# A change to a kernel

A Trainium2 kernel in Tile for eight cores. Each change is traced through the code before it is run; then its result is given, and at the end why.

## The inputs

From the reference program:

~~~python
kernel_name = 'mk_decoder_postln_d1_seqx_r8_9d1c9c'
~~~

The reference program's inputs, by name, type and shape, before any split over the cores:

~~~text
x: bfloat16 [4, 256, 512]
ctx_4096: bfloat16 [4, 1601, 512]
mask_1x1xSxS2_ff0: bfloat16 [1, 1, 256, 1601]
L0_attn_w_gate: bfloat16 [1376, 512]
L0_attn_w_up: bfloat16 [1376, 512]
L0_attn_w_down: bfloat16 [512, 1376]
L0_xattn_Wq: bfloat16 [4096, 512]
L0_xattn_Wk: bfloat16 [1024, 512]
L0_xattn_Wv: bfloat16 [1024, 512]
L0_xattn_Wo: bfloat16 [512, 4096]
L0_xattn_q_norm_w: bfloat16 [128]
L0_xattn_k_norm_w: bfloat16 [128]
L0_ffn_route_w: bfloat16 [8, 512]
L0_ffn_A: bfloat16 [8, 16, 512]
L0_ffn_Bw: bfloat16 [8, 512, 16]
~~~

## The kernel

This version passes the check below.

~~~python
from contextlib import ExitStack
from concourse import mybir
import concourse.bass as bass
from concourse.masks import make_identity
from concourse.replica_groups import get_cc_xor_peer_info, get_dma_mask_from_physical
from concourse.libnrt import logical_to_physical_core_id, PhysicalAddress
AF = mybir.ActivationFunctionType
ALU = mybir.AluOpType
BF = mybir.dt.bfloat16
F32 = mybir.dt.float32
CORES = [list(range(8))]
I = 1376
KEEP = I - I // 2
NKT = 13
NK = 1601
EPS = 1e-5
VW = 130
def input_shard_spec():
    pair = ("core_a", "core_b")
    return {
        "x": (pair, "hbm", None),
        "ctx_4096": (pair, None, None),
        "L0_xattn_Wq": ("hbm", None),
        "L0_xattn_Wk": ("hbm", None),
        "L0_xattn_Wv": ("hbm", None),
        "L0_xattn_Wo": (None, "hbm"),
    }
def kernel(tc, ins, outs):
    nc = tc.nc
    ET = mybir.EngineType
    with ExitStack() as es:
        sb = es.enter_context(tc.tile_pool(name="sb", bufs=1))
        wk2 = es.enter_context(tc.tile_pool(name="wk2", bufs=2))
        psS = es.enter_context(tc.tile_pool(name="psS", bufs=3, space=bass.MemoryType.PSUM))
        psO = es.enter_context(tc.tile_pool(name="psO", bufs=2, space=bass.MemoryType.PSUM))
        psM = es.enter_context(tc.tile_pool(name="psM", bufs=3, space=bass.MemoryType.PSUM))
        hbm = nc.sync.partition_id() % 2
        es.enter_context(tc.manual_schedule(engines={ET.PE, ET.Activation, ET.DVE, ET.Pool, ET.SP}))
        x_nat = sb.tile([128, 512], BF, name="x_nat")
        xT = sb.tile([128, 4, 128], BF, name="xT")
        wgT = sb.tile([128, 4, I], BF, name="wgT", tag="big0")
        wuT = sb.tile([128, 4, I], BF, name="wuT", tag="big1")
        wdT = sb.tile([128, 11, 512], BF, name="wdT", tag="wdwo")
        wkT = sb.tile([128, 4, 512], BF, name="wkT")
        wvT = sb.tile([128, 4, 512], BF, name="wvT")
        cT = sb.tile([128, 4, 1664], BF, name="cT")
        wqT = sb.tile([128, 4, 2048], BF, name="wqT")
        aT = sb.tile([128, 4, 128], BF, name="aT")
        rw_nat = sb.tile([8, 512], BF, name="rw_nat")
        bw_nat = sb.tile([128, 4, 8, 16], BF, name="bw_nat")
        qw = sb.tile([128, 1], BF, name="qw")
        kw = sb.tile([128, 1], BF, name="kw")
        mk_nat = sb.tile([128, 2, NK], BF, name="mk_nat", tag="mo")
        em_all = sb.tile([128, 4096], BF, name="em_all")
        em_nat = em_all[:, 0:2 * NKT * 128].rearrange("p (t k) -> p t k", t=2)
        emT = sb.tile([128, 2, NKT, 128], BF, name="emT")
        ld = nc.sync
        ctx = ins["ctx_4096"]
        wd = ins["L0_attn_w_down"]
        wq = ins["L0_xattn_Wq"]
        msk = ins["mask_1x1xSxS2_ff0"][0, 0]
        quarters = [(0, 352), (352, 704), (704, 1040), (1040, I)]
        kchunks = [(0, 256), (256, 512), (512, 1024), (1024, 1536), (1536, 1664)]
        wk = ins["L0_xattn_Wk"]
        ld.dma_start_transpose(out=wkT[:, :, 0:128], in_=wk[0:128])
        ld.dma_start_transpose(out=cT[:, :, 0:256], in_=ctx[0, 0:256, :])
        ld.dma_start_transpose(out=wkT[:, :, 128:512], in_=wk[128:512])
        ld.dma_start_transpose(out=cT[:, :, 256:512], in_=ctx[0, 256:512, :])
        ld.dma_start_transpose(out=xT[:], in_=ins["x"][0])
        for c0, c1 in quarters:
            ld.dma_start_transpose(out=wgT[:, :, c0:c1], in_=ins["L0_attn_w_gate"][c0:c1])
        ld.dma_start_transpose(out=cT[:, :, 512:1024], in_=ctx[0, 512:1024, :])
        ld.dma_start_transpose(out=wuT[:], in_=ins["L0_attn_w_up"][:, :])
        ld.dma_start_transpose(out=cT[:, :, 1024:1536], in_=ctx[0, 1024:1536, :])
        ld.dma_start_transpose(out=cT[:, :, 1536:1664], in_=ctx[0, NK - 128:NK, :])
        ld.dma_start_transpose(out=wvT[:], in_=ins["L0_xattn_Wv"][:, :])
        ld.dma_start(out=mk_nat[:, 0, :], in_=msk[bass.ds(hbm * 128, 128), :])
        ld.dma_start(out=mk_nat[:, 1, :], in_=msk[bass.ds(128 - hbm * 128, 128), :])
        ld.dma_start_transpose(out=wdT[:, 0:10, :], in_=wd[:, 0:1280])
        ld.dma_start_transpose(out=wdT[:, 10:11, :], in_=wd[:, I - 128:I])
        ld.dma_start(out=x_nat[:], in_=ins["x"][0])
        ld.dma_start_transpose(out=wqT[:, :, 0:1024], in_=wq[0:1024])
        ld.dma_start(out=qw[:], in_=ins["L0_xattn_q_norm_w"].rearrange("(p o) -> p o", o=1))
        ld.dma_start(out=kw[:], in_=ins["L0_xattn_k_norm_w"].rearrange("(p o) -> p o", o=1))
        warm = sb.tile([128, 512], BF, name="warm", tag="r")
        nc.vector.memset(warm[:], 0.0)
        ident = sb.tile([128, 128], BF, name="ident")
        make_identity(nc, ident[:])
        ones = sb.tile([128, 1], BF, name="ones")
        nc.gpsimd.memset(ones[:], 1.0)
        epsb = sb.tile([128, 1], F32, name="epsb")
        nc.gpsimd.memset(epsb[:], EPS)
        iota8 = sb.tile([128, 8], F32, name="iota8")
        for j in range(8):
            nc.gpsimd.memset(iota8[:, j:j + 1], float(j))
        NR = 10
        pw = sb.tile([128, NR + 2], F32, name="pw")
        for r in range(NR + 2):
            nc.gpsimd.memset(pw[:, r:r + 1], 2.0 ** (-r) / I)
        vaug = sb.tile([128, NKT, 4, VW], BF, name="vaug")
        nc.gpsimd.memset(vaug[:, :, :, 128:129], 1.0)
        nc.gpsimd.memset(em_nat[:, :, 1536:1599], 0.0)
        nc.gpsimd.memset(em_all[:, 2 * NKT * 128:4096], 0.0)
        kT = [sb.tile([128, 1664], BF, name=f"kT{g}") for g in range(4)]
        rk = sb.tile([128, 4, NKT], F32, name="rk")
        pend = []
        ssp = psO.tile([128, 512], F32, name="op", tag="o")
        def kgroup(g, c):
            c0, c1 = kchunks[c]
            kp = psS.tile([128, 512], F32, name="kp", tag="s")
            for k in range(4):
                nc.tensor.matmul(kp[:, 0:c1 - c0], lhsT=wkT[:, k, g * 128:(g + 1) * 128], rhs=cT[:, k, c0:c1], start=(k == 0), stop=(k == 3))
            nc.scalar.copy(out=kT[g][:, c0:c1], in_=kp[:, 0:c1 - c0])
        def ksq(g, c):
            c0, c1 = kchunks[c]
            sq = wk2.tile([128, 512], BF, name="sq", bufs=4)
            nc.gpsimd.tensor_tensor(out=sq[:, 0:c1 - c0], in0=kT[g][:, c0:c1], in1=kT[g][:, c0:c1], op=ALU.mult)
            pend.append((g, c, sq))
        def ssgroup():
            g, c, sq = pend.pop(0)
            c0, c1 = kchunks[c]
            for i in range((c1 - c0) // 128):
                kt = c0 // 128 + i
                nc.tensor.matmul(ssp[:, g * NKT + kt:g * NKT + kt + 1], lhsT=sq[:, i * 128:(i + 1) * 128], rhs=ones[:], start=True, stop=True)
        def vgroup(kt, eng):
            vp = psS.tile([128, 512], F32, name="vp", tag="s")
            for k in range(4):
                nc.tensor.matmul(vp[:], lhsT=cT[:, k, kt * 128:(kt + 1) * 128], rhs=wvT[:, k, :], start=(k == 0), stop=(k == 3))
            eng(out=vaug[:, kt, :, 0:128], in_=vp[:].rearrange("p (g d) -> p g d", g=4))
        for _ in range(9):
            wp = psS.tile([128, 512], F32, name="wp", tag="s")
            nc.tensor.matmul(wp[:], lhsT=warm[:, 0:128], rhs=warm[:], start=True, stop=True)
        nc.scalar.preload_act_table(AF.Silu)
        for g in range(4):
            kgroup(g, 0)
            ksq(g, 0)
        s = sb.tile([128, I], F32, name="s")
        a = sb.tile([128, I], F32, name="a")
        ab = sb.tile([128, I], BF, name="ab", tag="ab")
        asum = sb.tile([128, 5], F32, name="asum")
        for ci, (c0, c1) in enumerate(quarters):
            if ci % 2 == 0:
                for g in (ci, ci + 1):
                    kgroup(g, 1)
                    ksq(g, 1)
            hp = psM.tile([128, 512], F32, name="hp", tag="m")
            for k in range(4):
                nc.tensor.matmul(hp[:, 0:c1 - c0], lhsT=xT[:, k, :], rhs=wgT[:, k, c0:c1], start=(k == 0), stop=(k == 3))
            nc.scalar.activation(s[:, c0:c1], hp[:, 0:c1 - c0], AF.Silu)
            nc.scalar.activation(a[:, c0:c1], s[:, c0:c1], AF.Abs, accum_out=asum[:, ci:ci + 1])
            nc.vector.tensor_copy(out=ab[:, c0:c1], in_=a[:, c0:c1])
        nc.scalar.preload_act_table_set("natural_log_exp_and_others")
        u = sb.tile([128, I], F32, name="u", tag="u")
        su = sb.tile([128, I], F32, name="su")
        nc.vector.reduce_sum(out=asum[:, 4:5], in_=asum[:, 0:4], axis=mybir.AxisListType.X)
        dl = sb.tile([128, NR + 2], F32, name="dl")
        nc.vector.tensor_scalar(out=dl[:], in0=pw[:], scalar1=asum[:, 4:5], scalar2=None, op0=ALU.mult)
        thr = sb.tile([128, NR + 2], F32, name="thr")
        cnt = sb.tile([128, NR + 2], F32, name="cnt")
        sg = sb.tile([128, NR + 2], F32, name="sg")
        junk = sb.tile([128, I], BF, name="junk")
        for r in range(NR):
            cur = dl[:, 0:1] if r == 0 else thr[:, r:r + 1]
            nc.vector.tensor_scalar(out=junk[:], in0=ab[:], scalar1=cur, scalar2=0.0, op0=ALU.is_gt, op1=ALU.add, accum_out=cnt[:, r:r + 1])
            nc.vector.tensor_scalar(out=sg[:, r:r + 1], in0=cnt[:, r:r + 1], scalar1=KEEP + 0.5, scalar2=-0.5, op0=ALU.is_gt, op1=ALU.add)
            nc.vector.scalar_tensor_tensor(out=thr[:, r + 1:r + 2], in0=sg[:, r:r + 1], scalar=dl[:, r:r + 1], in1=cur, op0=ALU.mult, op1=ALU.add)
        hi = sb.tile([128, 2], F32, name="hi")
        nc.vector.scalar_tensor_tensor(out=hi[:, 0:1], in0=thr[:, NR:NR + 1], scalar=1.0 + 1.01 * 2.0 ** -8, in1=dl[:, NR:NR + 1], op0=ALU.mult, op1=ALU.add)
        nc.vector.tensor_scalar(out=hi[:, 1:2], in0=hi[:, 0:1], scalar1=-1.0, scalar2=None, op0=ALU.mult)
        def ugroup(ci):
            c0, c1 = [(0, 512), (512, 1024), (1024, I)][ci]
            up = psM.tile([128, 512], F32, name="up", tag="m")
            for k in range(4):
                nc.tensor.matmul(up[:, 0:c1 - c0], lhsT=xT[:, k, :], rhs=wuT[:, k, c0:c1], start=(k == 0), stop=(k == 3))
            nc.scalar.copy(out=u[:, c0:c1], in_=up[:, 0:c1 - c0])
            nc.gpsimd.tensor_tensor(out=su[:, c0:c1], in0=s[:, c0:c1], in1=u[:, c0:c1], op=ALU.mult)
        for g in range(4):
            kgroup(g, 2)
            ksq(g, 2)
            ssgroup()
        for ci in range(3):
            ugroup(ci)
            ssgroup()
        for g in range(4):
            kgroup(g, 3)
            ssgroup()
        for g in range(4):
            ksq(g, 3)
        signs = sb.tile([128, I], BF, name="signs", tag="jk")
        nc.scalar.activation(signs[:], a[:], AF.Sign, bias=hi[:, 1:2], accum_out=cnt[:, NR:NR + 1])
        for g in range(4):
            kgroup(g, 4)
            ksq(g, 4)
        def mask_factor(t, h):
            if h == 0:
                nc.scalar.activation(em_nat[:, t, 0:768], mk_nat[:, t, 0:768], AF.Exp)
            else:
                nc.scalar.activation(em_nat[:, t, 768:1536], mk_nat[:, t, 768:1536], AF.Exp)
                nc.scalar.activation(em_nat[:, t, 1599:1664], mk_nat[:, t, 1536:NK], AF.Exp)
                ld.dma_start_transpose(out=emT[:, t], in_=em_nat[:, t, :])
        for kt in range(2):
            vgroup(kt, nc.scalar.copy)
            ssgroup()
        ld.dma_start_transpose(out=wqT[:, :, 1024:2048], in_=wq[1024:2048])
        ld.dma_start_transpose(out=aT[:], in_=ins["L0_ffn_A"].rearrange("e r d -> (e r) d"))
        ld.dma_start(out=rw_nat[:], in_=ins["L0_ffn_route_w"][:, :])
        for c in range(4):
            ld.dma_start(out=bw_nat[:, c], in_=ins["L0_ffn_Bw"][:, c * 128:(c + 1) * 128, :].rearrange("e p r -> p e r"))
        low = sb.tile([128, I], F32, name="low", tag="big0")
        nc.vector.scalar_tensor_tensor(out=low[:], in0=a[:], scalar=hi[:, 0:1], in1=a[:], op0=ALU.is_le, op1=ALU.mult)
        m8 = sb.tile([128, 16], F32, name="m8")
        nc.vector.max(out=m8[:, 0:8], in_=low[:])
        nidx = sb.tile([128, 1], F32, name="nidx")
        nc.vector.tensor_scalar(out=nidx[:], in0=cnt[:, NR:NR + 1], scalar1=-0.5, scalar2=float(KEEP - I // 2), op0=ALU.mult, op1=ALU.add)
        nc.vector.tensor_scalar(out=nidx[:], in0=nidx[:], scalar1=0.0, scalar2=7.0, op0=ALU.max, op1=ALU.min)
        nc.vector.scalar_tensor_tensor(out=m8[:, 8:16], in0=iota8[:], scalar=nidx[:], in1=m8[:, 0:8], op0=ALU.is_ge, op1=ALU.mult)
        tst = sb.tile([128, 1], F32, name="tst")
        nc.vector.reduce_max(out=tst[:], in_=m8[:, 8:16], axis=mybir.AxisListType.X)
        gu = sb.tile([128, I], BF, name="gu", tag="ab")
        nc.vector.scalar_tensor_tensor(out=gu[:, 0:768], in0=a[:, 0:768], scalar=tst[:], in1=su[:, 0:768], op0=ALU.is_gt, op1=ALU.mult)
        nc.vector.scalar_tensor_tensor(out=gu[:, 768:I], in0=a[:, 768:I], scalar=tst[:], in1=su[:, 768:I], op0=ALU.is_gt, op1=ALU.mult)
        nc.vector.memset(wdT[0:32, 10, :], 0.0)
        guT = sb.tile([128, 11, 128], BF, name="guT", tag="jk")
        for lo_, hi_ in ((0, 6), (6, 11)):
            tp = psM.tile([128, 8, 128], BF, name="tp", tag="m")
            for i in range(lo_, hi_):
                c0 = i * 128 if i < 10 else I - 128
                nc.tensor.transpose(tp[:, i - lo_, :], gu[:, c0:c0 + 128], ident[:])
            nc.scalar.copy(out=guT[:, lo_:hi_, :], in_=tp[:, 0:hi_ - lo_, :])
        yp = psM.tile([128, 512], F32, name="yp", tag="m")
        for i in range(11):
            nc.tensor.matmul(yp[:], lhsT=guT[:, i, :], rhs=wdT[:, i, :], start=(i == 0), stop=(i == 10))
        for i in range(4):
            mask_factor(i // 2, i % 2)
        woT = sb.tile([128, 16, 512], BF, name="woT", tag="wdwo")
        ld.dma_start_transpose(out=woT[:], in_=ins["L0_xattn_Wo"][:, :])
        def layernorm(src, dst, nm, fill=()):
            st = sb.tile([128, 6], F32, name=nm + "st")
            mv = sb.tile([128, 4], F32, name=nm + "mv")
            nc.vector.bn_stats(out=st[:], in_=src)
            nc.vector.bn_aggr(out=mv[:, 0:2], in_=st[:])
            nc.scalar.activation(mv[:, 2:3], mv[:, 1:2], AF.Ln, bias=epsb[:])
            nc.scalar.activation(mv[:, 3:4], mv[:, 2:3], AF.Exp, scale=-0.5)
            for i, d in enumerate(dst):
                nc.vector.tensor_scalar(out=d, in0=src[:, i * 256:(i + 1) * 256], scalar1=mv[:, 0:1], scalar2=mv[:, 3:4], op0=ALU.subtract, op1=ALU.mult)
            return mv
        r1 = sb.tile([128, 512], F32, name="r1", tag="r")
        nc.vector.tensor_tensor(out=r1[:], in0=yp[:], in1=x_nat[:], op=ALU.add)
        x1 = sb.tile([128, 512], F32, name="x1")
        x1b = sb.tile([128, 512], BF, name="x1b")
        mv1 = layernorm(r1[:], (x1b[:, 0:256], x1b[:, 256:512]), "ln1")
        vgroup(2, nc.vector.tensor_copy)
        vgroup(3, nc.vector.tensor_copy)
        x1T = [sb.tile([128, 4, 128], BF, name=f"x1T{t}") for t in range(2)]
        for h in range(2):
            tp = psM.tile([128, 8, 128], BF, name="tp", tag="m")
            for k in range(2):
                nc.tensor.transpose(tp[:, k, :], x1b[:, (2 * h + k) * 128:(2 * h + k + 1) * 128], ident[:])
            nc.scalar.copy(out=x1T[0][:, 2 * h:2 * h + 2, :], in_=tp[:, 0:2, :])
        while pend:
            ssgroup()
        lnk = sb.tile([128, 4, NKT], F32, name="lnk")
        def rk_all():
            nc.scalar.activation(lnk[:].rearrange("p g k -> p (g k)"), ssp[:, 0:4 * NKT], AF.Ln, scale=1.0 / 128, bias=epsb[:])
            nc.scalar.activation(rk[:].rearrange("p g k -> p (g k)"), lnk[:].rearrange("p g k -> p (g k)"), AF.Exp, scale=-0.5)
        nc.vector.tensor_scalar(out=x1[:], in0=r1[:], scalar1=mv1[:, 0:1], scalar2=mv1[:, 3:4], op0=ALU.subtract, op1=ALU.mult)
        wqk = sb.tile([128, 1], F32, name="wqk")
        nc.vector.scalar_tensor_tensor(out=wqk[:], in0=qw[:], scalar=128.0 ** -0.5, in1=kw[:], op0=ALU.mult, op1=ALU.mult)
        qT = {}
        oT = sb.tile([128, 2, 16, 128], BF, name="oT", tag="mo")
        units = [(0, 0), (0, 1), (1, 0), (1, 1), (1, 2), (1, 3), (0, 2), (0, 3)]
        class QProj:
            def __init__(self, t, g):
                self.t, self.g = t, g
            def mm(self):
                self.qp = psM.tile([128, 512], F32, name="qp", tag="m")
                for k in range(4):
                    nc.tensor.matmul(self.qp[:], lhsT=x1T[self.t][:, k, :], rhs=wqT[:, k, self.g * 512:(self.g + 1) * 512], start=(k == 0), stop=(k == 3))
            def sq(self, eng=None):
                self.qe = wk2.tile([128, 4, 128], BF, name="qe")
                nc.vector.tensor_copy(out=self.qe[:].rearrange("p j d -> p (j d)"), in_=self.qp[:])
                self.qj = wk2.tile([128, 4, 128], BF, name="qj")
                (eng or nc.gpsimd).tensor_tensor(out=self.qj[:], in0=self.qe[:], in1=self.qe[:], op=ALU.mult)
            def first(self):
                self.qp = psM.tile([128, 512], F32, name="qp", tag="m")
                qe = self.qp[:].rearrange("p (j d) -> p j d", j=4)
                self.ssq = wk2.tile([128, 12], F32, name="ssq")
                qj = wk2.tile([128, 128], F32, name="qjf", bufs=1)
                for j in range(4):
                    for k in range(4):
                        nc.tensor.matmul(qe[:, j, :], lhsT=x1T[self.t][:, k, :], rhs=wqT[:, k, (self.g * 4 + j) * 128:(self.g * 4 + j + 1) * 128], start=(k == 0), stop=(k == 3))
                    nc.scalar.activation(qj[:], qe[:, j, :], AF.Square, accum_out=self.ssq[:, j:j + 1])
                self.rs()
                self.qs = wk2.tile([128, 4, 128], BF, name="qs")
                q = sb.tile([128, 512], BF, name=f"qT{self.t}{self.g}")
                for h in range(2):
                    hs = slice(2 * h, 2 * h + 2)
                    nc.vector.tensor_tensor(out=self.qs[:, hs], in0=qe[:, hs], in1=self.ssq[:, 8 + 2 * h:10 + 2 * h].unsqueeze(2).to_broadcast([128, 2, 128]), op=ALU.mult)
                    tq = psM.tile([128, 8, 128], BF, name="tq", tag="m")
                    for j in range(2):
                        nc.tensor.transpose(tq[:, j, :], self.qs[:, 2 * h + j, :], ident[:])
                    nc.vector.tensor_scalar(out=q[:, h * 256:(h + 1) * 256], in0=tq[:, 0:2, :].rearrange("p j d -> p (j d)"), scalar1=wqk[:], scalar2=None, op0=ALU.mult)
                qT[self.t, self.g] = q
            def red(self):
                self.ssq = wk2.tile([128, 12], F32, name="ssq")
                nc.vector.reduce_sum(out=self.ssq[:, 0:4], in_=self.qj[:], axis=mybir.AxisListType.X)
            def rs(self):
                nc.scalar.activation(self.ssq[:, 4:8], self.ssq[:, 0:4], AF.Ln, scale=1.0 / 128, bias=epsb[:])
                nc.scalar.activation(self.ssq[:, 8:12], self.ssq[:, 4:8], AF.Exp, scale=-0.5)
            def nrm(self):
                self.qs = wk2.tile([128, 4, 128], BF, name="qs")
                nc.vector.tensor_tensor(out=self.qs[:], in0=self.qe[:], in1=self.ssq[:, 8:12].unsqueeze(2).to_broadcast([128, 4, 128]), op=ALU.mult)
            def tr(self):
                self.tq = psM.tile([128, 8, 128], BF, name="tq", tag="m")
                for j in range(4):
                    nc.tensor.transpose(self.tq[:, j, :], self.qs[:, j, :], ident[:])
            def ev(self):
                q = sb.tile([128, 512], BF, name=f"qT{self.t}{self.g}")
                nc.vector.tensor_scalar(out=q[:], in0=self.tq[:, 0:4, :].rearrange("p j d -> p (j d)"), scalar1=wqk[:], scalar2=None, op0=ALU.mult)
                qT[self.t, self.g] = q
        class PV:
            def __init__(self, t, g, P):
                self.t, self.g, self.P, self.i = t, g, P, 0
                self.op = [None, None]
            def mm(self, n):
                for _ in range(n):
                    if self.i == 52:
                        return
                    j, kt = divmod(self.i, NKT)
                    if self.i % 26 == 0:
                        self.op[j // 2] = psO.tile([128, 512], F32, name="op", tag="o")
                    nc.tensor.matmul(self.op[j // 2][:, (j % 2) * 129:(j % 2) * 129 + 129], lhsT=self.P[:, kt, j * 128:(j + 1) * 128], rhs=vaug[:, kt, self.g, 0:129], start=(kt == 0), stop=(kt == NKT - 1))
                    self.i += 1
            def nrm(self, h):
                if h == 0:
                    self.on = wk2.tile([128, 4, 128], BF, name="on")
                ov = self.op[h][:, 0:258].rearrange("p (b d) -> p b d", b=2)
                rd = wk2.tile([128, 2, 1], F32, name="rd")
                nc.vector.reciprocal(out=rd[:], in_=ov[:, :, 128:129])
                nc.vector.tensor_tensor(out=self.on[:, 2 * h:2 * h + 2, :], in0=ov[:, :, 0:128], in1=rd[:].to_broadcast([128, 2, 128]), op=ALU.mult)
            def tr(self):
                self.tq = psM.tile([128, 8, 128], BF, name="tq", tag="m")
                for j in range(4):
                    nc.tensor.transpose(self.tq[:, j, :], self.on[:, j, :], ident[:])
            def ev(self):
                nc.vector.tensor_copy(out=oT[:, self.t, self.g * 4:(self.g + 1) * 4, :], in_=self.tq[:, 0:4, :])
        def qk(t, g, kt, P):
            sp = psS.tile([128, 512], F32, name="sp", tag="s")
            nc.tensor.matmul(sp[:], lhsT=kT[g][:, kt * 128:(kt + 1) * 128], rhs=qT[t, g][:], start=True, stop=True)
            nc.scalar.activation(P[:, kt], sp[:], AF.Exp, scale=rk[:, g, kt:kt + 1])
        def em(t, kt, P):
            pv = P[:, kt].rearrange("p (j q) -> p j q", j=4)
            nc.vector.tensor_tensor(out=pv, in0=pv, in1=emT[:, t, kt].unsqueeze(1).to_broadcast([128, 4, 128]), op=ALU.mult)
        arT = sb.tile([128, 4, 136], BF, name="arT")
        bwT = sb.tile([128, 4, 128], BF, name="bwT")
        def prep_ar():
            nc.vector.tensor_copy(out=arT[:, :, 0:128], in_=aT[:])
            tp = psM.tile([128, 8, 128], BF, name="tp", tag="m")
            for k in range(4):
                nc.tensor.transpose(tp[:, k, 0:8], rw_nat[:, k * 128:(k + 1) * 128], ident[0:8, 0:8])
            nc.vector.tensor_copy(out=arT[:, :, 128:136], in_=tp[:, 0:4, 0:8])
        onesq = sb.tile([128, 128], BF, name="onesq")
        nc.gpsimd.memset(onesq[:], 1.0)
        cs = sb.tile([128, 136], F32, name="cs")
        def prep_cs():
            cp = psM.tile([128, 512], F32, name="cp", tag="m")
            for k in range(4):
                nc.tensor.matmul(cp[:, 0:136], lhsT=onesq[:], rhs=arT[:, k, :], start=(k == 0), stop=(k == 3))
            nc.vector.tensor_copy(out=cs[:], in_=cp[:, 0:136])
        def prep_bw():
            tp = psM.tile([128, 8, 128], BF, name="tp", tag="m")
            for c in range(4):
                nc.tensor.transpose(tp[:, c, :], bw_nat[:, c].rearrange("p e r -> p (e r)"), ident[:])
            nc.vector.tensor_copy(out=bwT[:], in_=tp[:, 0:4, :])
        q = QProj(*units[0])
        q.first()
        rk_all()
        part = sb.tile([128, 512], F32, name="part")
        gat = em_all[:].rearrange("p (r d) -> p r d", r=8)
        cc = es.enter_context(tc.collective(replica_groups=CORES, shared_outs=[x1T[1][:], part[:], gat], sems=3))
        def to_partner(dst, src, sem):
            for arm in tc.SwitchCoreId([mybir.EngineType.Pool], n=512):
                p = get_cc_xor_peer_info(arm.logical, 1, node_id_4=arm.node_id_4)
                cc.remote_dma(dst, src, remote_sem=sem, pid=p.peer_pid, routing_id=p.peer_routing_id, dma_engine_mask=p.peer_dma_mask)
            cc.wait_inc(sem, 16, acquire=[dst])
        to_partner(x1T[1][:], x1T[0][:], cc.sems[0])
        mine = sb.tile([128, 512], F32, name="mine")
        xo = [None, None]
        def wo(t, g, first, last):
            if first:
                xo[t] = psM.tile([128, 512], F32, name="xo", tag="m")
            for j in range(4):
                nc.tensor.matmul(xo[t][:], lhsT=oT[:, t, g * 4 + j, :], rhs=woT[:, g * 4 + j, :], start=(first and j == 0), stop=(last and j == 3))
        pv = pvp = None
        for n, (t, g) in enumerate(units):
            P = sb.tile([128, NKT, 512], BF, name="P", tag=f"big{n % 2}")
            nq = QProj(*units[n + 1]) if n + 1 < len(units) else None
            at = {}
            if pvp:
                at.setdefault(1, []).append(lambda pvp=pvp: pvp.nrm(1))
                at.setdefault(4, []).append(pvp.tr)
                at.setdefault(4, []).append(pvp.ev)
            if nq and n == 0:
                for st_, f in ((0, nq.mm), (1, lambda: nq.sq(nc.vector)), (2, nq.red), (5, nq.rs), (6, nq.nrm), (9, nq.tr), (9, nq.ev)):
                    at.setdefault(st_, []).append(f)
            elif nq:
                for st_, f in ((0, nq.mm), (1, nq.sq), (4, nq.red), (6, nq.rs), (7, nq.nrm), (10, nq.tr), (10, nq.ev)):
                    at.setdefault(st_, []).append(f)
            if pv:
                at.setdefault(8, []).append(lambda pv=pv: pv.nrm(0))
            if n == 0:
                at.setdefault(4, []).append(prep_ar)
                at.setdefault(7, []).append(prep_bw)
                at.setdefault(10, []).append(prep_cs)
            for kt in range(NKT):
                qk(t, g, kt, P)
                if pv:
                    pv.mm(4)
                elif kt >= 2 and kt - 2 < 9:
                    vgroup(kt + 2, nc.vector.tensor_copy if kt % 2 else nc.scalar.copy)
                for f in at.get(kt, ()):
                    f()
                em(t, kt, P)
            pvp = pv
            pv = PV(t, g, P)
        pvp.nrm(1)
        pv.mm(26)
        pvp.tr()
        pvp.ev()
        pv.nrm(0)
        pv.mm(26)
        for gg in range(4):
            wo(1, gg, gg == 0, gg == 3)
        pv.nrm(1)
        nc.scalar.copy(out=mine[:], in_=xo[1][:])
        to_partner(part[:], mine[:], cc.sems[1])
        for gg in range(3):
            wo(0, gg, gg == 0, False)
        pv.tr()
        pv.ev()
        wo(0, 3, False, True)
        nc.vector.tensor_tensor(out=part[:], in0=part[:], in1=x1[:], op=ALU.add)
        halves = [(0, 256), (256, 512)]
        r2 = sb.tile([128, 512], F32, name="r2", tag="r")
        r2b = sb.tile([128, 512], BF, name="r2b")
        st2 = sb.tile([128, 2, 6], F32, name="st2")
        mv2 = sb.tile([128, 6], F32, name="mv2")
        x2T = sb.tile([128, 4, 128], BF, name="x2T")
        for h, (c0, c1) in enumerate(halves):
            nc.vector.tensor_tensor(out=r2[:, c0:c1], in0=xo[0][:, c0:c1], in1=part[:, c0:c1], op=ALU.add)
            nc.scalar.copy(out=r2b[:, c0:c1], in_=r2[:, c0:c1])
            tp = psM.tile([128, 8, 128], BF, name="tp", tag="m")
            for k in range(2):
                nc.tensor.transpose(tp[:, k, :], r2b[:, c0 + k * 128:c0 + (k + 1) * 128], ident[:])
            if h:
                for hh, (d0, d1) in enumerate(halves):
                    nc.vector.bn_stats(out=st2[:, hh, :], in_=r2[:, d0:d1])
                nc.vector.bn_aggr(out=mv2[:, 0:2], in_=st2[:])
                nc.vector.tensor_copy(out=x2T[:, 2:4, :], in_=tp[:, 0:2, :])
            else:
                nc.scalar.copy(out=x2T[:, 0:2, :], in_=tp[:, 0:2, :])
        nc.scalar.activation(mv2[:, 2:3], mv2[:, 1:2], AF.Ln, bias=epsb[:])
        nc.scalar.activation(mv2[:, 3:4], mv2[:, 2:3], AF.Exp, scale=-0.5)
        nc.scalar.activation(mv2[:, 4:5], mv2[:, 2:3], AF.Exp, scale=-1.0)
        nc.vector.tensor_scalar(out=mv2[:, 5:6], in0=mv2[:, 0:1], scalar1=-1.0, scalar2=None, op0=ALU.mult)
        fp = psM.tile([128, 512], F32, name="fp", tag="m")
        for k in range(4):
            nc.tensor.matmul(fp[:, 0:136], lhsT=x2T[:, k, :], rhs=arT[:, k, :], start=(k == 0), stop=(k == 3))
        fpn = sb.tile([128, 136], F32, name="fpn")
        nc.vector.scalar_tensor_tensor(out=fpn[:], in0=cs[:], scalar=mv2[:, 5:6], in1=fp[:, 0:136], op0=ALU.mult, op1=ALU.add)
        lmax = sb.tile([128, 2], F32, name="lmax")
        nc.vector.reduce_max(out=lmax[:, 0:1], in_=fpn[:, 128:136], axis=mybir.AxisListType.X)
        nc.vector.tensor_scalar(out=lmax[:, 1:2], in0=lmax[:, 0:1], scalar1=mv2[:, 4:5], scalar2=None, op0=ALU.mult)
        lg = sb.tile([128, 8], F32, name="lg")
        nc.vector.tensor_scalar(out=lg[:], in0=fpn[:, 128:136], scalar1=lmax[:, 0:1], scalar2=lmax[:, 1:2], op0=ALU.is_equal, op1=ALU.mult)
        wh = sb.tile([128, 8, 16], BF, name="wh")
        nc.vector.tensor_tensor(out=wh[:], in0=fpn[:, 0:128].rearrange("p (e r) -> p e r", e=8), in1=lg[:].unsqueeze(2).to_broadcast([128, 8, 16]), op=ALU.mult)
        x2 = sb.tile([128, 512], F32, name="x2")
        nc.vector.tensor_scalar(out=x2[:], in0=r2[:], scalar1=mv2[:, 0:1], scalar2=mv2[:, 3:4], op0=ALU.subtract, op1=ALU.mult)
        tp = psM.tile([128, 8, 128], BF, name="tp", tag="m")
        nc.tensor.transpose(tp[:, 0, :], wh[:].rearrange("p e r -> p (e r)"), ident[:])
        whT = sb.tile([128, 128], BF, name="whT")
        nc.scalar.copy(out=whT[:], in_=tp[:, 0, :])
        zp = psM.tile([128, 512], F32, name="zp", tag="m")
        r3 = sb.tile([128, 512], F32, name="r3", tag="r")
        st3 = sb.tile([128, 2, 6], F32, name="st3")
        mv3 = sb.tile([128, 4], F32, name="mv3")
        for h, (c0, c1) in enumerate(halves):
            nc.tensor.matmul(zp[:, c0:c1], lhsT=whT[:], rhs=bwT[:].rearrange("p c o -> p (c o)")[:, c0:c1], start=True, stop=True)
            nc.vector.tensor_tensor(out=r3[:, c0:c1], in0=zp[:, c0:c1], in1=x2[:, c0:c1], op=ALU.add)
            nc.vector.bn_stats(out=st3[:, h, :], in_=r3[:, c0:c1])
        nc.vector.bn_aggr(out=mv3[:, 0:2], in_=st3[:])
        nc.scalar.activation(mv3[:, 2:3], mv3[:, 1:2], AF.Ln, bias=epsb[:])
        nc.scalar.activation(mv3[:, 3:4], mv3[:, 2:3], AF.Exp, scale=-0.5)
        fin = sb.tile([128, 512], BF, name="fin")
        nc.vector.tensor_scalar(out=fin[:], in0=r3[:], scalar1=mv3[:, 0:1], scalar2=mv3[:, 3:4], op0=ALU.subtract, op1=ALU.mult)
        for arm in tc.SwitchCoreId([mybir.EngineType.Pool], n=512):
            r = arm.logical % 8
            me = logical_to_physical_core_id(arm.logical, arm.node_id_4)
            tg = logical_to_physical_core_id(arm.logical - r, arm.node_id_4)
            pa = PhysicalAddress.from_phys(tg)
            legal = get_dma_mask_from_physical(me, tg)
            mask = 0
            for e in range(16):
                if legal >> e & 1 and bin(mask).count("1") < 8:
                    mask |= 1 << e
            assert bin(mask).count("1") == 8
            cc.remote_dma(gat[:, r, :], fin[:], remote_sem=cc.sems[2], pid=pa.pnc, routing_id=pa.rid, dma_engine_mask=mask)
            if r == 0:
                cc.wait_inc(cc.sems[2], 64, acquire=[gat])
        nc.sync.dma_start(out=outs[0].rearrange("b (h p) d -> p (b h) d", p=128), in_=gat)
~~~

## The check

Each version is built for the chip and then run in the instruction-level simulator with its race detector on. The run must end, and the outputs must be finite and agree with the reference within bounds. A version can fail by a data race, a semaphore race, a deadlock, NaN or inf, wrong values, a read of memory that it has not written, or a refusal by the build. The simulator fills memory that was never written with NaN and refuses most reads of bytes that still belong to an earlier tile. Tile gives a tile its slot at its first write; tiles of one tag take their slots in the order in which the code first writes them, while other ready work may be reordered; a deadlock over slots is found when the kernel is built.

## Change 1, to the kernel above

~~~diff
--- before.py
+++ after.py
@@ -62,16 +62,18 @@
         quarters = [(0, 352), (352, 704), (704, 1040), (1040, I)]
         kchunks = [(0, 256), (256, 512), (512, 1024), (1024, 1536), (1536, 1664)]
         wk = ins["L0_xattn_Wk"]
+        ld2 = nc.scalar
+        wg = ins["L0_attn_w_gate"]
         ld.dma_start_transpose(out=wkT[:, :, 0:128], in_=wk[0:128])
-        ld.dma_start_transpose(out=cT[:, :, 0:256], in_=ctx[0, 0:256, :])
+        ld2.dma_start_transpose(out=cT[:, :, 0:256], in_=ctx[0, 0:256, :])
         ld.dma_start_transpose(out=wkT[:, :, 128:512], in_=wk[128:512])
+        ld2.dma_start_transpose(out=xT[:], in_=ins["x"][0])
         ld.dma_start_transpose(out=cT[:, :, 256:512], in_=ctx[0, 256:512, :])
-        ld.dma_start_transpose(out=xT[:], in_=ins["x"][0])
-        for c0, c1 in quarters:
-            ld.dma_start_transpose(out=wgT[:, :, c0:c1], in_=ins["L0_attn_w_gate"][c0:c1])
+        for ci, (c0, c1) in enumerate(quarters):
+            (ld2, ld)[ci % 2].dma_start_transpose(out=wgT[:, :, c0:c1], in_=wg[c0:c1])
         ld.dma_start_transpose(out=cT[:, :, 512:1024], in_=ctx[0, 512:1024, :])
+        ld.dma_start_transpose(out=cT[:, :, 1024:1536], in_=ctx[0, 1024:1536, :])
         ld.dma_start_transpose(out=wuT[:], in_=ins["L0_attn_w_up"][:, :])
-        ld.dma_start_transpose(out=cT[:, :, 1024:1536], in_=ctx[0, 1024:1536, :])
         ld.dma_start_transpose(out=cT[:, :, 1536:1664], in_=ctx[0, NK - 128:NK, :])
         ld.dma_start_transpose(out=wvT[:], in_=ins["L0_xattn_Wv"][:, :])
         ld.dma_start(out=mk_nat[:, 0, :], in_=msk[bass.ds(hbm * 128, 128), :])
@@ -105,12 +107,16 @@
         rk = sb.tile([128, 4, NKT], F32, name="rk")
         pend = []
         ssp = psO.tile([128, 512], F32, name="op", tag="o")
-        def kgroup(g, c):
+        def kgroup(g, c, square=False):
             c0, c1 = kchunks[c]
             kp = psS.tile([128, 512], F32, name="kp", tag="s")
             for k in range(4):
                 nc.tensor.matmul(kp[:, 0:c1 - c0], lhsT=wkT[:, k, g * 128:(g + 1) * 128], rhs=cT[:, k, c0:c1], start=(k == 0), stop=(k == 3))
             nc.scalar.copy(out=kT[g][:, c0:c1], in_=kp[:, 0:c1 - c0])
+            if square:
+                sq = wk2.tile([128, 512], BF, name="sq", bufs=4)
+                nc.scalar.activation(sq[:, 0:c1 - c0], kp[:, 0:c1 - c0], AF.Square)
+                pend.append((g, c, sq))
         def ksq(g, c):
             c0, c1 = kchunks[c]
             sq = wk2.tile([128, 512], BF, name="sq", bufs=4)
@@ -174,23 +180,20 @@
                 nc.tensor.matmul(up[:, 0:c1 - c0], lhsT=xT[:, k, :], rhs=wuT[:, k, c0:c1], start=(k == 0), stop=(k == 3))
             nc.scalar.copy(out=u[:, c0:c1], in_=up[:, 0:c1 - c0])
             nc.gpsimd.tensor_tensor(out=su[:, c0:c1], in0=s[:, c0:c1], in1=u[:, c0:c1], op=ALU.mult)
-        for g in range(4):
-            kgroup(g, 2)
-            ksq(g, 2)
-            ssgroup()
+        for c in (2, 3):
+            for g in range(4):
+                kgroup(g, c, c == 3)
+                if c == 2:
+                    ksq(g, c)
+                ssgroup()
         for ci in range(3):
             ugroup(ci)
             ssgroup()
         for g in range(4):
-            kgroup(g, 3)
-            ssgroup()
-        for g in range(4):
-            ksq(g, 3)
+            kgroup(g, 4, True)
+        vgroup(0, nc.scalar.copy)
         signs = sb.tile([128, I], BF, name="signs", tag="jk")
         nc.scalar.activation(signs[:], a[:], AF.Sign, bias=hi[:, 1:2], accum_out=cnt[:, NR:NR + 1])
-        for g in range(4):
-            kgroup(g, 4)
-            ksq(g, 4)
         def mask_factor(t, h):
             if h == 0:
                 nc.scalar.activation(em_nat[:, t, 0:768], mk_nat[:, t, 0:768], AF.Exp)
@@ -198,9 +201,10 @@
                 nc.scalar.activation(em_nat[:, t, 768:1536], mk_nat[:, t, 768:1536], AF.Exp)
                 nc.scalar.activation(em_nat[:, t, 1599:1664], mk_nat[:, t, 1536:NK], AF.Exp)
                 ld.dma_start_transpose(out=emT[:, t], in_=em_nat[:, t, :])
-        for kt in range(2):
+        for kt in range(1, 7):
             vgroup(kt, nc.scalar.copy)
-            ssgroup()
+            if pend:
+                ssgroup()
         ld.dma_start_transpose(out=wqT[:, :, 1024:2048], in_=wq[1024:2048])
         ld.dma_start_transpose(out=aT[:], in_=ins["L0_ffn_A"].rearrange("e r d -> (e r) d"))
         ld.dma_start(out=rw_nat[:], in_=ins["L0_ffn_route_w"][:, :])
@@ -249,8 +253,8 @@
         x1 = sb.tile([128, 512], F32, name="x1")
         x1b = sb.tile([128, 512], BF, name="x1b")
         mv1 = layernorm(r1[:], (x1b[:, 0:256], x1b[:, 256:512]), "ln1")
-        vgroup(2, nc.vector.tensor_copy)
-        vgroup(3, nc.vector.tensor_copy)
+        vgroup(7, nc.scalar.copy)
+        vgroup(8, nc.scalar.copy)
         x1T = [sb.tile([128, 4, 128], BF, name=f"x1T{t}") for t in range(2)]
         for h in range(2):
             tp = psM.tile([128, 8, 128], BF, name="tp", tag="m")
@@ -268,7 +272,7 @@
         nc.vector.scalar_tensor_tensor(out=wqk[:], in0=qw[:], scalar=128.0 ** -0.5, in1=kw[:], op0=ALU.mult, op1=ALU.mult)
         qT = {}
         oT = sb.tile([128, 2, 16, 128], BF, name="oT", tag="mo")
-        units = [(0, 0), (0, 1), (1, 0), (1, 1), (1, 2), (1, 3), (0, 2), (0, 3)]
+        units = [(0, 0), (0, 1), (0, 2), (1, 0), (1, 1), (1, 2), (1, 3), (0, 3)]
         class QProj:
             def __init__(self, t, g):
                 self.t, self.g = t, g
@@ -291,6 +295,8 @@
                         nc.tensor.matmul(qe[:, j, :], lhsT=x1T[self.t][:, k, :], rhs=wqT[:, k, (self.g * 4 + j) * 128:(self.g * 4 + j + 1) * 128], start=(k == 0), stop=(k == 3))
                     nc.scalar.activation(qj[:], qe[:, j, :], AF.Square, accum_out=self.ssq[:, j:j + 1])
                 self.rs()
+                vgroup(9, nc.scalar.copy)
+                vgroup(10, nc.scalar.copy)
                 self.qs = wk2.tile([128, 4, 128], BF, name="qs")
                 q = sb.tile([128, 512], BF, name=f"qT{self.t}{self.g}")
                 for h in range(2):
@@ -416,8 +422,8 @@
                 qk(t, g, kt, P)
                 if pv:
                     pv.mm(4)
-                elif kt >= 2 and kt - 2 < 9:
-                    vgroup(kt + 2, nc.vector.tensor_copy if kt % 2 else nc.scalar.copy)
+                elif kt in (3, 5):
+                    vgroup(11 + kt // 4, nc.vector.tensor_copy if kt % 2 else nc.scalar.copy)
                 for f in at.get(kt, ()):
                     f()
                 em(t, kt, P)
~~~

### Trace

1. Hunks in diff order.
 - Loads: `ld2 = nc.scalar` takes `cT[:, :, 0:256]`, `xT` and two quarters of `wgT`. The `cT[:, :, 1024:1536]` load moves ahead of `wuT`.
 - `kgroup` gains `square`: a second tile() site for `sq` (wk2, bufs=4), written on ScalarE from `kp`, plus a `pend` entry.
 - The middle section: chunks 2 and 3 in one loop, chunk 3 squared on ScalarE. `ugroup` now follows chunk 3, then come chunk 4 (squared on ScalarE) and `vgroup(0)`.
 - `vgroup` calls 1..6 with `if pend: ssgroup()`; 7, 8 after the layer norm; 9, 10 inside `first`; 11, 12 in unit 0. All use psS tag "s".
 - `units` is reordered.

2. Loads. Could the transposes on two queues corrupt each other? The Trainium skill's DMA page says transposing streams on SP and ACT must be serialized by completion. Tile inserts those waits itself. The waits run from earlier to later in scheduled order, so they form no cycle. The names `wg` and `ld2` are defined before use. Each destination slice is still loaded once: quarters 0 and 2 go to `ld2`, 1 and 3 to `ld`. Closed.

3. Operand legality of the new square. `nc.scalar.activation(sq[:, 0:c1 - c0], kp[:, 0:c1 - c0], AF.Square)` reads fp32 PSUM and writes bf16 SBUF. The PSUM page allows ScalarE reads of PSUM. The widths are 512 for chunk 3 and 128 for chunk 4, both within the tile. Legal.

4. `vgroup` coverage. The calls give kt 0; 1..6; 7, 8; 9, 10. In unit 0, kt=3 gives 11 + 3//4 = 11 and kt=5 gives 11 + 5//4 = 12. All 13 key tiles of `vaug` are written once, before unit 1 runs `pv.mm`. `cT` is fully loaded. Nothing unwritten is read here.

5. `units`. All eight (t, g) pairs remain. At the end `pvp` is (1,3) and `pv` is (0,3), as before, so `wo(1, gg)` follows `pvp.ev()` and `wo(0, 3)` follows `pv.ev()`. (0,2) is projected during unit 1 from the second half of `wqT`, whose load precedes it in code. Closed.

6. The `sq` slots. Number the `sq` tiles in code order. Chunk 0 gives 0..3, chunk 1 gives 4..7, chunk 2 gives 8..11 (all on Pool). Chunk 3 gives 12..15 and chunk 4 gives 16..19 (on ScalarE). Both sites use the same pool and name `sq`, so they share one tag with four slots. Tile n can be first written only after tile n-4 has been read by its `ssgroup`, called ss(n-4) here.

7. PE order of `ssgroup`. No call is made in chunks 0 and 1, so `pend` holds 8. The chunk 2 loop appends 8..11 and pops 0..3: K(0,2), ss0, ..., K(3,2), ss3. The chunk 3 loop gives K(0,3), ss4, K(1,3), ss5, K(2,3), ss6, K(3,3), ss7. Then come U0, ss8, U1, ss9, U2, ss10, then K(0..3,4), vgroup 0, vgroup 1, ss11, vgroup 2, ss12, and so on.

8. Was the backlog safe before? In the old code a late `sq` slot stalled only Pool. `kp` was released by `nc.scalar.copy(out=kT[g]...)` alone, and neither PE nor ScalarE waited on Pool in that stretch. PE therefore always reached the next `ssgroup`. A backlog of eight against four slots was harmless there.

9. The new wait, first trip of chunk 3. `kgroup(0, 3, True)`: ScalarE copies `kp` to `kT[0]`, then wants to write sq12. Tiles 8..11 fill the four slots before sq12 in first-write order, so sq12 waits for ss8. ss8 is on PE after U0, which is after K(3,3). With ScalarE's work kept in written order, the copies for K(1,3) and K(2,3) stay behind this square.

10. Can PE still reach ss8? psS has `bufs=3`. K(0,3) takes one slot, whose release now also needs square 12. K(1,3) takes a second, whose copy is queued behind square 12. K(2,3) takes the third, likewise. Between these calls only `ssgroup` runs, and it writes `ssp` in psO, so no psS slot is freed. K(3,3) needs a fourth slot. The cycle is: K(3,3) on PE waits for `kp` of K(0,3); that waits for square 12 on ScalarE; that waits for ss8; that stands after K(3,3) on PE.

11. Does Pool break it? ksq 8..11 need ss4..ss7. sq8, sq9 and sq10 can be written after ss4..ss6; sq11 needs ss7, also after K(3,3). Since sq11 precedes sq12, this tightens the cycle.

12. Could reordering open it? ss8 does not depend on K(3,3) by data, so a scheduler free to move PE work might hoist U0 and ss8. However, `tc.manual_schedule(engines={ET.PE, ET.Activation, ET.DVE, ET.Pool, ET.SP})` names every engine; its definition is not printed, but the name points to written order being kept. A second jam of the same kind lies ahead. Square 15 needs ss11, written after `vgroup(1)`. With square 15 stalled, K(3,3) keeps its slot, K(0,4) and K(1,4) take the other two, and K(2,4) cannot start, while ss11 is beyond it. Under written order this would stop the kernel even if the first were absent.

13. Weighing. Loads, coverage, unit order and operands close. The ScalarE squares put a four-slot wait into the engine that also frees the three PSUM slots PE needs to reach the releasing matmul. It is met at chunk 3, before any output, and is independent of timing under written order. The forecast is a deadlock over slots, probably found at the build.

Verdict before the run: it deadlocks (chance of passing: 8 in 100).

### Result

The version deadlocked.

~~~text
concourse.bass_interp.DeadlockException: Deadlock detected!
Tile kp_427 (needed by I-428, InstMatmult from kernel.py::114) is waiting for a slot of tag 's' of pool 'psS' (bufs=3); all of that tag's slots are held by kp_397, kp_407, kp_417.
Tile sq_393 (needed by I-394, InstTensorTensor from kernel.py::123) is waiting for a slot of tag 'sq' (without tag= or offset=, a tile's tag is its name) of pool 'wk2' (bufs=4); all of that tag's slots are held by sq_296, sq_363, sq_373, sq_383.
If the tiles on a line above must be live at the same time, raise bufs= for their tag or give some of them another tag.
Core 0, ins I-404, InstActivation from kernel.py::118 deadlocked waiting for instruction I-394, InstTensorTensor from kernel.py::123 to start in instruction I-404
Core 0, ins I-412, InstTensorCopy from kernel.py::115 deadlocked waiting for instruction I-404, InstActivation from kernel.py::118 to start in instruction I-412
Core 0, ins I-414, InstActivation from kernel.py::118 deadlocked waiting for instruction I-404, InstActivation from kernel.py::118 to start in instruction I-414
Core 0, ins I-414, InstActivation from kernel.py::118 deadlocked waiting for instruction I-412, InstTensorCopy from kernel.py::115 to start in instruction I-414
Core 0, ins I-422, InstTensorCopy from kernel.py::115 deadlocked waiting for instruction I-414, InstActivation from kernel.py::118 to start in instruction I-422
Core 0, ins I-424, InstActivation from kernel.py::118 deadlocked waiting for instruction I-414, InstActivation from kernel.py::118 to start in instruction I-424
Core 0, ins I-424, InstActivation from kernel.py::118 deadlocked waiting for instruction I-422, InstTensorCopy from kernel.py::115 to start in instruction I-424
Core 0, ins I-429, InstMatmult from kernel.py::114 deadlocked waiting for instruction I-428, InstMatmult from kernel.py::114 to start in instruction I-429
[cut]
~~~

## Trying a fix

Steps 9 to 11 hold: kp_427 is K(3,3), blocked by kp_397, kp_407, kp_417; I-404 is square 12, behind I-394, whose sq_393 (tile 11) needs ss7. Repair: two reductions per chunk 2 trip, and ss15 before chunk 4, cover both of step 12's jams.

~~~diff
--- before.py
+++ after.py
@@ -186,8 +186,10 @@
                 if c == 2:
                     ksq(g, c)
+                    ssgroup()
                 ssgroup()
         for ci in range(3):
             ugroup(ci)
             ssgroup()
+        ssgroup()
         for g in range(4):
             kgroup(g, 4, True)
~~~

Chunk 2 now pops tiles 0 to 7, so Pool's tile 11 is free before K(0,3). Each chunk 3 square needs only the ssgroup directly after its own projection, with no psS slot between. The three ugroup trips and the added call pop 12 to 15 before chunk 4. No memory is added and pend never empties early: 20 entries, 16 popped there, four left. The main risk is a hidden fault in the regrouped value projections or unit order. Chance of passing: 88 in 100.

The patched version passed the check.

The run confirms that both edits together clear the deadlock; the patched version was not run on a chip. The patch cures the fault and keeps the ScalarE squares. By recount the first edit alone covers the jam of steps 9 to 11 and the second one of step 12. The second edit was not left out in any run, and by the same count it is not needed. "never empties early" holds only in that no `ssgroup` call finds `pend` empty: the added call does empty it before chunk 4, which then appends the last four entries.

## Why change 1 failed

The deciding rule, from the code and the message, is that a slot wait now sits on ScalarE, the engine whose in-order work also frees PE's PSUM slots. The matmul that ends that wait must not stand on PE behind a request for a PSUM slot that only ScalarE work held back by the wait can free. Before the change the squares sat on Pool, so ScalarE's copies freed `kp` whatever the squares waited for.

On a chip. The build stops while the instructions are being ordered, so no program exists and nothing reaches a chip.

The trace in hindsight. Steps 9 to 11 decided it, and they hold.

Step 5 is false in "as before" for `pvp`: the old `units` ended (1,3), (0,2), (0,3), so `pvp` was (0,2) at the end. Its conclusion stands, since in the new order `pvp.ev()` for (1,3) precedes `wo(1, gg)`.

Step 8 is false in "neither PE nor ScalarE waited on Pool": each `ssgroup` matmul on PE reads an `sq` tile that Pool wrote. What protected the old order is that the slot each such tile needed was freed by an earlier matmul, and ScalarE never waited for an `sq` slot.

Step 12 leaned on the unprinted `manual_schedule`; the result shows that no reordering opened the cycle. Its second jam, square 15 against ss11, was not reached. The patched version lacks it, since its chunk 3 loop emits ss11 directly after K(3,3), with no psS tile between. The call added before chunk 4 emits ss15 early. Without it, K(3,4), `vgroup(0)` and `vgroup(1)` would take exactly the three psS slots before ss15, which is still reachable.

To carry over. When work that takes a pool slot moves onto the engine that also frees PSUM slots, check that PE reaches the instruction releasing that pool slot without needing a PSUM slot that only work held behind the wait can free.
